# A change to a kernel

A Trainium2 kernel in Tile. Each change is traced through the code before it is run; then its result is given, and at the end why.

## The inputs

The reference program's inputs, by name, type and shape:

~~~text
x: float32 [8, 512, 512]
ctx_1024: float32 [8, 77, 512]
L0_xattn_Wq: float32 [512, 512]
L0_xattn_bq: float32 [512]
L0_xattn_Wk: float32 [512, 512]
L0_xattn_bk: float32 [512]
L0_xattn_Wv: float32 [512, 512]
L0_xattn_bv: float32 [512]
L0_xattn_Wo: float32 [512, 512]
L0_xattn_bo: float32 [512]
L0_ffn_ln1_weight: float32 [512]
L0_ffn_ln1_bias: float32 [512]
L0_ffn_ln2_weight: float32 [512]
L0_ffn_ln2_bias: float32 [512]
L0_ffn_qkv_weight: float32 [768, 512]
L0_ffn_proj_weight: float32 [512, 512]
L0_ffn_router_weight: float32 [512, 8]
L0_ffn_moe_w1: float32 [8, 512, 1024]
L0_ffn_moe_w2: float32 [8, 1024, 512]
~~~

## The kernel

This version passes the check below.

~~~python
from contextlib import ExitStack
import concourse.bass as bass
import concourse.tile as tile
from concourse import mybir
from concourse._compat import with_exitstack
from concourse.masks import make_identity
F32 = mybir.dt.float32
FR = mybir.dt.float32r
I32 = mybir.dt.int32
AF = mybir.ActivationFunctionType
ALU = mybir.AluOpType
AX = mybir.AxisListType
PSUM = bass.MemoryType.PSUM
DRAM = bass.MemoryType.DRAM
P = 128
D = 512
C = D // P
S = 8
L = 512
NB = L // P
NT = S * NB
SK = 77
HPC = 4
HK = HPC * SK
KCH = 103
KOFF = (0, 103, 205)
G = 4
QKV = 768
QH = QKV // 2
LATE = 32
SOON = 2
E = 8
F = 1024
FC = F // P
CAP = 1280
J = CAP // P
EPS = 1e-5
SCALE = 32.0 ** -0.5
NEG = -1.0e30
ZW = D + E
@with_exitstack
def xattn_moe_kernel(
    ctx: ExitStack,
    tc: tile.TileContext,
    x, ctxT, Wq, bq, Wk, bk, Wv, bv, Wo, bo,
    ln1w, ln1b, ln2w, ln2b, qkvT, projT, router, w1, w2, out,
):
    nc = tc.nc
    v, act, gp, pe = nc.vector, nc.scalar, nc.gpsimd, nc.tensor
    const = ctx.enter_context(tc.tile_pool(name="const", bufs=1))
    dram = ctx.enter_context(tc.tile_pool(name="dram", bufs=1, space=DRAM))
    zbuf = dram.tile([S * L, ZW], F32, name="zbuf")
    xbbuf = dram.tile([S * L, D], F32, name="xbbuf")
    obuf = dram.tile([S, P, C, 2, L], F32, name="obuf")
    vbuf = dram.tile([S, SK, 2, D], F32, name="vbuf")
    ident = const.tile([P, P], F32, name="ident")
    make_identity(nc, ident)
    ones_f = const.tile([P, P], F32, name="ones_f")
    gp.memset(ones_f, 1.0)
    ones = const.tile([P, P], FR, name="ones")
    v.tensor_copy(ones, ones_f)
    before_f = const.tile([P, P], F32, name="before_f")
    gp.affine_select(
        out=before_f, in_=ones_f, pattern=[[1, P]], compare_op=ALU.is_gt, fill=0.0,
        base=0, channel_multiplier=-1,
    )
    before = const.tile([P, P], FR, name="before")
    v.tensor_copy(before, before_f)
    mhalf = const.tile([P, 2, NB], F32, name="mhalf")
    gp.memset(mhalf, -0.5)
    vecs = []
    def vec(ap, name):
        t = const.tile([P, C], F32, name=name)
        vecs.append((t, ap))
        return t
    bq_s, bk_s = vec(bq, "bq_s"), vec(bk, "bk_s")
    l1w, l1b = vec(ln1w, "l1w"), vec(ln1b, "l1b")
    l2w, l2b = vec(ln2w, "l2w"), vec(ln2b, "l2b")
    gidx = const.tile([P, E * J], I32, name="gidx")
    sidx = const.tile([P, E * J], I32, name="sidx")
    cnt = const.tile([P, E], I32, name="cnt")
    def passes(out, hi_l, lo_l, hi_r, lo_r, first, last, pin=False):
        ins = pe.matmul(out, hi_l, hi_r, start=first, stop=False)
        if pin:
            tc.keep_in_program_order(ins)
        pe.matmul(out, hi_l, lo_r, start=False, stop=False)
        pe.matmul(out, lo_l, hi_r, start=False, stop=last)
    def split(hi, lo, src, hi_eng, lo_eng):
        (hi_eng.copy if hi_eng is act else hi_eng.tensor_copy)(hi, src)
        lo_eng.tensor_tensor(lo, src, hi, ALU.subtract)
    def minus_mean_r(pool, mv, r):
        t = pool.tile(list(r.shape), F32, name="nmr")
        gp.tensor_tensor(t, mv[:, :, 0:1].rearrange("p t o -> p (t o)"), r, ALU.mult)
        gp.tensor_scalar(t, t, -1.0, None, ALU.mult)
        return t
    def load_weight(raws, hi, lo, w, n, tag="raw"):
        for c in range(C):
            raw = raws.tile([P, QKV], F32, name="raw", tag=tag)
            nc.sync.dma_start(out=raw[:, 0:n], in_=w[c * P : (c + 1) * P, :])
            split(hi[:, c, :], lo[:, c, :], raw[:, 0:n], act, v)
    with ExitStack() as st1:
        px = st1.enter_context(tc.tile_pool(name="a_x", bufs=2))
        pxt = st1.enter_context(tc.tile_pool(name="a_xt", bufs=2))
        pwq = st1.enter_context(tc.tile_pool(name="a_wq", bufs=1))
        pkt = st1.enter_context(tc.tile_pool(name="a_kt", bufs=1))
        pd0 = st1.enter_context(tc.tile_pool(name="a_d0", bufs=1))
        wts = st1.enter_context(tc.tile_pool(name="a_w", bufs=1))
        ps_t = st1.enter_context(tc.tile_pool(name="a_ps_t", bufs=2, space=PSUM))
        wq_h = pwq.tile([P, C, D], FR, name="wq_h")
        wq_l = pwq.tile([P, C, D], FR, name="wq_l")
        identr = wts.tile([P, P], FR, name="identr")
        v.tensor_copy(identr, ident)
        cmask_f = wts.tile([P, HPC, SK], F32, name="cmask_f")
        gp.memset(cmask_f, 0.0)
        gp.affine_select(
            out=cmask_f, in_=cmask_f, pattern=[[0, HPC], [-1, SK]], compare_op=ALU.is_ge,
            fill=NEG, base=0, channel_multiplier=1,
        )
        cmask = wts.tile([P, HK], FR, name="cmask")
        v.tensor_copy(cmask, cmask_f.rearrange("p j k -> p (j k)"))
        bo_s = pkt.tile([P, D], F32, name="bo_s")
        kT = pkt.tile([P, C, S * SK], F32, name="kT")
        kdiag = [
            p.tile([P, 2, C, HPC, SK], FR, name=f"kdiag{i}") for i, p in enumerate((pd0, wts))
        ]
        vdiag = [
            p.tile([KCH, 2, 3, C, P], FR, name=f"vdiag{i}") for i, p in enumerate((pd0, wts))
        ]
        for t in kdiag:
            gp.memset(t.bitcast(F32), 0.0)
        for t in vdiag:
            gp.memset(t.bitcast(F32), 0.0)
        xs, xTs, qs, pTs, scs = {}, {}, {}, {}, {}
        def load_x(s):
            x4 = px.tile([P, NB, D], F32, name="x4")
            nc.sync.dma_start(
                out=x4, in_=x[s * L : (s + 1) * L, :].rearrange("(t p) d -> p t d", p=P)
            )
            xs[s] = [x4]
        def stats_x(s, t):
            if t == 0:
                xs[s].append(px.tile([P, NB, 2], F32, name="mv"))
            st = px.tile([P, 6], F32, name="st")
            v.bn_stats(st, xs[s][0][:, t, :])
            v.bn_aggr(xs[s][1][:, t, :], st)
        def norm_x(s):
            mv = xs[s].pop()
            r = px.tile([P, NB], F32, name="r")
            gp.tensor_scalar(r, mv[:, :, 1:2].rearrange("p t o -> p (t o)"), EPS, None, ALU.add)
            gp.tensor_tensor(r, r, mhalf[:, 0, :], ALU.pow)
            xs[s] += [r, minus_mean_r(px, mv, r)]
            xTs[s] = pxt.tile([P, 2, C, L], FR, name="xT")
        def transpose_x(s, t):
            x4, r, nmr = xs[s]
            xn = px.tile([P, D], F32, name="xn")
            gp.tensor_scalar(
                xn, x4[:, t, :], r[:, t : t + 1], nmr[:, t : t + 1], ALU.mult, ALU.add
            )
            tps = ps_t.tile([P, C, P], F32, name="tp")
            for c in range(C):
                pe.transpose(tps[:, c, :], xn[:, c * P : (c + 1) * P], ident)
            ts = slice(t * P, (t + 1) * P)
            split(xTs[s][:, 0, :, ts], xTs[s][:, 1, :, ts], tps, act, v)
            gp.tensor_tensor(x4[:, t, :], x4[:, t, :], bo_s, ALU.add)
            if t == NB - 1:
                nc.sync.dma_start(
                    out=xbbuf[s * L : (s + 1) * L, :].rearrange("(t p) d -> p t d", p=P), in_=x4
                )
        with ExitStack() as st0:
            kp = st0.enter_context(tc.tile_pool(name="k_w", bufs=1))
            kr = st0.enter_context(tc.tile_pool(name="k_r", bufs=4))
            kv2 = st0.enter_context(tc.tile_pool(name="k_v", bufs=2))
            ps_k = st0.enter_context(tc.tile_pool(name="k_ps", bufs=2, space=PSUM))
            ps_v = st0.enter_context(tc.tile_pool(name="k_psv", bufs=2, space=PSUM))
            wk_h = kp.tile([P, C, D], FR, name="wk_h")
            wk_l = kp.tile([P, C, D], FR, name="wk_l")
            ct_h = kp.tile([P, C, S * SK], FR, name="ct_h")
            ct_l = kp.tile([P, C, S * SK], FR, name="ct_l")
            wv_h = kp.tile([P, C, D], FR, name="wv_h")
            wv_l = kp.tile([P, C, D], FR, name="wv_l")
            def take(hi, lo, src, n, c):
                raw = kr.tile([P, S * SK], F32, name="raw")
                nc.sync.dma_start(out=raw[:, 0:n], in_=src[c * P : (c + 1) * P, :])
                split(hi[:, c, :], lo[:, c, :], raw[:, 0:n], act, v)
            for c in range(C):
                take(ct_h, ct_l, ctxT, S * SK, c)
                take(wk_h, wk_l, Wk, D, c)
            for c in range(C):
                take(wv_h, wv_l, Wv, D, c)
            for t, ap in vecs:
                nc.sync.dma_start(out=t, in_=ap)
            bv_s = kp.tile([P, D], F32, name="bv_s")
            nc.sync.dma_start(out=bv_s, in_=bv.partition_broadcast(P))
            nc.sync.dma_start(out=bo_s, in_=bo.partition_broadcast(P))
            load_x(0)
            for c in range(C):
                take(wq_h, wq_l, Wq, D, c)
            load_x(1)
            for m2 in range(C // 2):
                ms = (2 * m2, 2 * m2 + 1)
                kps = {m: ps_k.tile([P, 2, 512], F32, name="kps") for m in ms}
                for c in range(C):
                    for m in ms:
                        ws = slice(m * P, (m + 1) * P)
                        for h in range(2):
                            cols = slice(h * HK, (h + 1) * HK)
                            passes(
                                kps[m][:, h, 0:HK], wk_h[:, c, ws], wk_l[:, c, ws],
                                ct_h[:, c, cols], ct_l[:, c, cols], c == 0, c == C - 1,
                            )
                for m in ms:
                    act.activation(
                        kT[:, m, :].rearrange("p (h n) -> p h n", h=2), kps[m][:, :, 0:HK],
                        AF.Identity, bias=bk_s[:, m : m + 1],
                    )
            for s in range(S):
                vps = ps_v.tile([SK, D], F32, name="vps")
                ks = slice(s * SK, (s + 1) * SK)
                for c in range(C):
                    passes(
                        vps, ct_h[:, c, ks], ct_l[:, c, ks], wv_h[:, c, :], wv_l[:, c, :],
                        c == 0, c == C - 1,
                    )
                raw = kr.tile([P, S * SK], F32, name="raw")
                vf = raw[:SK, 0:D]
                v.tensor_tensor(vf, vps, bv_s[:SK, :], ALU.add)
                vr = kv2.tile([SK, 2, D], FR, name="vr")
                split(vr[:, 0, :], vr[:, 1, :], vf, act, gp)
                nc.sync.dma_start(out=vbuf[s], in_=vr.bitcast(F32))
        p5, p4, p2, p3 = (
            st1.enter_context(tc.tile_pool(name=f"a_{n}", bufs=n, reuse_waits="tile"))
            for n in (5, 4, 2, 3)
        )
        ps_s = st1.enter_context(tc.tile_pool(name="a_ps_s", bufs=2, space=PSUM, reuse_waits="tile"))
        ps_m = st1.enter_context(tc.tile_pool(name="a_ps_m", bufs=2, space=PSUM, reuse_waits="tile"))
        def keys(s, j):
            kd = kdiag[s % 2]
            rows = slice(32 * j, 32 * j + 32)
            split(
                kd[rows, 0, :, j, :], kd[rows, 1, :, j, :],
                kT[rows, :, s * SK : (s + 1) * SK], act, gp,
            )
        def values(s):
            vd = vdiag[s % 2]
            for i in range(3):
                for j in range(HPC):
                    own = max(KOFF[i], i * KCH)
                    a, b = max(own, j * SK), min(KOFF[i] + KCH, (j + 1) * SK)
                    if a < b:
                        for hl in range(2):
                            nc.sync.dma_start(
                                out=vd[a - KOFF[i] : b - KOFF[i], hl, i, :, 32 * j : 32 * j + 32]
                                .bitcast(F32),
                                in_=vbuf[s, a - j * SK : b - j * SK, hl, :].rearrange(
                                    "k (c d) -> k c d", c=C
                                )[:, :, 32 * j : 32 * j + 32],
                            )
        def queries(s, m):
            qps = ps_m.tile([P, L], F32, name="mm")
            ws = slice(m * P, (m + 1) * P)
            for c in range(C):
                passes(
                    qps, wq_h[:, c, ws], wq_l[:, c, ws], xTs[s][:, 0, c, :], xTs[s][:, 1, c, :],
                    c == 0, c == C - 1,
                )
            q = p5.tile([P, 2, L], FR, name="q")
            act.activation(q[:, 0, :], qps, AF.Identity, bias=bq_s[:, m : m + 1])
            v.scalar_tensor_tensor(
                q[:, 1, :], qps, bq_s[:, m : m + 1], q[:, 0, :], ALU.add, ALU.subtract
            )
            qs[s, m] = q
        def scores(s, c, tp):
            q, kd = qs[s, c], kdiag[s % 2]
            kc = [kd[:, hl, c, :, :].rearrange("p j k -> p (j k)") for hl in range(2)]
            sps = ps_s.tile([P, 2, 512], F32, name="sps")
            for k in range(2):
                t = 2 * tp + k
                ts = slice(t * P, (t + 1) * P)
                if t == 0:
                    pe.matmul(sps[:, k, 0:HK], identr, cmask, start=True, stop=False)
                passes(sps[:, k, 0:HK], q[:, 0, ts], q[:, 1, ts], kc[0], kc[1], t > 0, True)
            sv = sps[:, :, 0:HK].rearrange("p k (j n) -> p k j n", n=SK)
            mx = p3.tile([P, 2, HPC], F32, name="mx")
            v.tensor_reduce(mx, sv, AX.X, ALU.max)
            gp.tensor_scalar(mx, mx, -SCALE, None, ALU.mult)
            sc = p4.tile([P, 2, HPC, SK], F32, name="sc")
            sm = p4.tile([P, 2, HPC], F32, name="sm")
            for k in range(2):
                for j in range(HPC):
                    act.activation(
                        sc[:, k, j, :], sps[:, k, j * SK : (j + 1) * SK], AF.Exp,
                        bias=mx[:, k, j : j + 1], scale=SCALE,
                        accum_out=sm[:, k, j : j + 1] if tp else None,
                    )
            scs[s, c, tp] = sc, sm
        def normalise_p(s, c, tp):
            sc, sm = scs[s, c, tp]
            if tp == 0:
                v.tensor_reduce(sm, sc, AX.X, ALU.add)
            v.reciprocal(sm, sm)
            gp.tensor_tensor(
                sc, sc, sm.unsqueeze(3).to_broadcast([P, 2, HPC, SK]), ALU.mult
            )
        def transpose_p(s, c, tp):
            if tp == 0:
                pTs[s, c] = p2.tile([KCH, 2, 3, L], FR, name="pT")
            pT, sc = pTs[s, c], scs.pop((s, c, tp))[0]
            for k in range(2):
                t = 2 * tp + k
                scf = sc[:, k, :, :].rearrange("p j n -> p (j n)")
                tps = ps_t.tile([P, C, P], F32, name="tp")
                for i in range(3):
                    pe.transpose(tps[:KCH, i, :], scf[:, KOFF[i] : KOFF[i] + KCH], ident)
                ts = slice(t * P, (t + 1) * P)
                split(pT[:, 0, :, ts], pT[:, 1, :, ts], tps[:KCH, 0:3, :], act, v)
        def attend(s, c):
            pT, vd = pTs.pop((s, c)), vdiag[s % 2]
            ops = ps_m.tile([P, L], F32, name="mm")
            for i in range(3):
                passes(
                    ops, vd[:, 0, i, c, :], vd[:, 1, i, c, :], pT[:, 0, i, :], pT[:, 1, i, :],
                    i == 0, i == 2,
                )
            o = p3.tile([P, 2, L], FR, name="o")
            split(o[:, 0, :], o[:, 1, :], ops, act, v)
            nc.sync.dma_start(out=obuf[s, :, c, :, :], in_=o.bitcast(F32))
        def unit(h):
            return h // 8, h // 2 % 4, h % 2
        H = S * C * 2
        for h in range(-14, H + 3):
            if 0 <= h < H:
                scores(*unit(h))
            if 0 <= h - 1 < H:
                normalise_p(*unit(h - 1))
            if 0 <= h - 2 < H:
                transpose_p(*unit(h - 2))
            if 0 <= h - 3 < H and h % 2 == 0:
                attend(*unit(h - 3)[:2])
            for s in range(S):
                d = h - 8 * s
                if d == -14 and s > 1:
                    load_x(s)
                if -12 <= d < -8:
                    stats_x(s, d + 12)
                if d == -9:
                    norm_x(s)
                if -8 <= d < -4:
                    transpose_x(s, d + 8)
                if -6 <= d < -2:
                    keys(s, d + 6)
                if d == -3:
                    values(s)
                if d in (-4, -2, 0, 2):
                    queries(s, d // 2 + 2)
    with ExitStack() as st2:
        def pool(name, bufs, **kw):
            return st2.enter_context(
                tc.tile_pool(name=name, bufs=bufs, reuse_waits="tile", **kw)
            )
        p4 = pool("b_4", 4)
        pwo = pool("b_wo", 1)
        pwqkv = pool("b_wqkv", 1)
        pot = pool("b_ot", 2)
        pz = pool("b_z", 2)
        psm = pool("b_sm", 2)
        pres = pool("b_res", 10)
        pq = pool("b_q", 3)
        pkv = pool("b_kv", 2)
        p3 = pool("b_3", 3)
        wp = pool("b_w", 1)
        p1 = pool("b_1", 1)
        p2 = pool("b_2", 2)
        phid = pool("b_hid", 9)
        ps_t = pool("b_ps_t", 2, space=PSUM)
        ps_m = pool("b_ps_m", 4, space=PSUM)
        ps_r = pool("b_ps_r", 1, space=PSUM)
        ps_i = pool("b_ps_i", 1, space=PSUM)
        wo_h = pwo.tile([P, C, D], FR, name="wo_h")
        wo_l = pwo.tile([P, C, D], FR, name="wo_l")
        load_weight(p4, wo_h, wo_l, Wo, D, "pr")
        def in_columns(b):
            t = pz.tile([P, D], F32, name="z").rearrange("p (c n) -> p c n", c=C)
            v.tensor_copy(t, b.unsqueeze(2).to_broadcast([P, C, P]))
            return t
        bc = in_columns(l1b)
        wqkv_h = pwqkv.tile([P, C, QKV], FR, name="wqkv_h")
        wqkv_l = pwqkv.tile([P, C, QKV], FR, name="wqkv_l")
        bps = [ps_m.tile([P, D], F32, name="mm") for _ in range(2)]
        for c in range(C):
            raw = p4.tile([P, QKV], F32, name="raw", tag="pr")
            nc.sync.dma_start(out=raw, in_=qkvT[c * P : (c + 1) * P, :])
            act.activation(wqkv_h[:, c, :], raw, AF.Copy, scale=l1w[:, c : c + 1])
            v.scalar_tensor_tensor(
                wqkv_l[:, c, :], raw, l1w[:, c : c + 1], wqkv_h[:, c, :], ALU.mult, ALU.subtract
            )
            for h in range(2):
                pe.matmul(
                    bps[h][:, 0:QH], bc[:, c, :], raw[:, h * QH : (h + 1) * QH],
                    start=(c == 0), stop=(c == C - 1),
                )
        qb = pwqkv.tile([64, 2, QH], FR, name="qb")
        gp.memset(qb.bitcast(F32), 0.0)
        for h in range(2):
            hi = p4.tile([P, QH], FR, name="hi", tag="pr")
            v.tensor_copy(hi[0:64, :], bps[h][0:64, 0:QH])
            v.tensor_copy(qb[0:1, h, :], bps[h][0:1, 0:QH])
            v.tensor_tensor(qb[32:33, h, :], bps[h][32:33, 0:QH], hi[32:33, :], ALU.subtract)
        taken = wp.tile([P, E], FR, name="taken")
        gp.memset(taken.bitcast(F32), 0.0)
        idps = ps_i.tile([P, E * J], F32, name="idps")
        wpr_h = wp.tile([P, C, D], FR, name="wpr_h")
        wpr_l = wp.tile([P, C, D], FR, name="wpr_l")
        wrt = wp.tile([P, C, E], F32, name="wrt")
        rb = wp.tile([P, E], F32, name="rb")
        lsb = wp.tile([P, S, NB, E], F32, name="lsb")
        tok1 = wp.tile([P, S, NB], F32, name="tok1")
        first = wp.tile([P, NB, E], F32, name="first")
        ebase = wp.tile([P, NB, E], F32, name="ebase")
        col = wp.tile([P, P], F32, name="col")
        def prepare_later_steps():
            load_weight(p4, wpr_h, wpr_l, projT, D, "pr")
            nc.sync.dma_start(out=wrt, in_=router.rearrange("(c p) d -> p c d", p=P))
            bps = ps_r.tile([P, NB, E], F32, name="lps")
            bc = in_columns(l2b)
            for c in range(C):
                pe.matmul(
                    bps[:, 0, :], bc[:, c, :], wrt[:, c, :], start=(c == 0), stop=(c == C - 1)
                )
            v.tensor_copy(rb, bps[:, 0, :])
            for c in range(C):
                v.tensor_scalar(wrt[:, c, :], wrt[:, c, :], l2w[:, c : c + 1], None, ALU.mult)
            tok_i = wp.tile([P, S, NB], I32, name="tok_i")
            gp.iota(tok_i, pattern=[[L, S], [P, NB]], base=1, channel_multiplier=1)
            v.tensor_copy(tok1, tok_i)
            int8s = wp.tile([P, NB, E], I32, name="int8s")
            gp.iota(int8s, pattern=[[0, NB], [-1, E]], base=E, channel_multiplier=0)
            v.tensor_copy(first, int8s)
            v.tensor_scalar(ebase, first, -float(CAP), float(E * CAP), ALU.mult, ALU.add)
            col_i = wp.tile([P, P], I32, name="col_i")
            gp.iota(col_i, pattern=[[1, P]], base=0, channel_multiplier=0)
            v.tensor_copy(col, col_i)
        def transposed(src):
            tps = ps_t.tile([P, C, P], F32, name="tp")
            for c in range(C):
                ins = pe.transpose(tps[:, c, :], src[:, c * P : (c + 1) * P], ident)
                if c == 0:
                    tc.keep_in_program_order(ins)
            return tps
        HS = S // 2
        tiles = [(s, 0) for s in range(HS)]
        for t in range(NB - 1):
            for s in range(HS):
                tiles += [(HS + s, t), (s, t + 1)]
        tiles += [(HS + s, NB - 1) for s in range(HS)]
        def late(k):
            return LATE <= k
        kvs = {}
        ress, hids, zs, qs, scs, aos, z2s, mvs, rs = ({} for _ in range(9))
        def add_stats(key, k, ps, dst):
            if k % 2 == 0:
                mvs[key, k // 2] = psm.tile([P, 2, 2], F32, name=f"mv{key}")
            mv = mvs[key, k // 2][:, k % 2, :]
            if not late(k):
                v.scalar_tensor_tensor(
                    dst, ps, 1.0, dst, ALU.mult, ALU.add, accum_out=mv[:, 0:1]
                )
            else:
                pe.matmul(ps, ident, dst, start=False, stop=True)
                act.activation(dst, ps, AF.Copy, accum_out=mv[:, 0:1])
            v.tensor_scalar(mv[:, 0:1], mv[:, 0:1], -1.0 / D, None, ALU.mult)
            act.activation(ps, dst, AF.Square, bias=mv[:, 0:1], accum_out=mv[:, 1:2])
        def load(k):
            s, t = tiles[k]
            r0 = s * L + t * P
            res = pres.tile([P, D], F32, name="res")
            nc.sync.dma_start(out=res, in_=xbbuf[r0 : r0 + P, :])
            oT = pot.tile([P, C, 2, P], FR, name="oT")
            nc.sync.dma_start(out=oT.bitcast(F32), in_=obuf[s, :, :, :, t * P : (t + 1) * P])
            ress[k] = res, oT
        def cross_out(k):
            res, oT = ress[k]
            wps = ps_m.tile([P, D], F32, name="mm")
            for c in range(C):
                passes(
                    wps, oT[:, c, 0, :], oT[:, c, 1, :], wo_h[:, c, :], wo_l[:, c, :],
                    c == 0, c == C - 1 and not late(k), c == 0,
                )
            add_stats(1, k, wps, res)
        def norm1(u):
            mv = mvs.pop((1, u))
            var = mv[:, :, 1:2].rearrange("p t o -> p (t o)")
            r = psm.tile([P, 2, 2], F32, name="r")
            gp.tensor_scalar(r[:, 0, :], var, 1.0 / D, EPS, ALU.mult, ALU.add)
            gp.tensor_scalar(r[:, 1, :], var, (1.0 + EPS) / D, EPS * EPS, ALU.mult, ALU.add)
            gp.tensor_tensor(r, r, mhalf[:, :, 0:2], ALU.pow)
            nmr = psm.tile([P, 2, 2], F32, name="nmr1")
            mean = mv[:, :, 0:1].rearrange("p t o -> p o t")
            gp.tensor_tensor(nmr, r, mean.to_broadcast([P, 2, 2]), ALU.mult)
            rs[1, u] = r, nmr
        def norm_z(k):
            r, nmr = rs[1, k // 2]
            u = k % 2
            hid = phid.tile([P, D], F32, name="hid")
            z = pz.tile([P, D], F32, name="z")
            for i, dst in ((1, z), (0, hid)):
                act.activation(
                    dst, ress[k][0], AF.Identity, bias=nmr[:, i, u : u + 1],
                    scale=r[:, i, u : u + 1],
                )
            hids[k] = hid
            zs[k] = z
        def turn_z(k):
            hl = pz.tile([P, 2, C, P], FR, name="zThl")
            split(hl[:, 0], hl[:, 1], transposed(zs.pop(k)), act, v)
            zs[k] = hl
        def queries(k):
            s, t = tiles[k]
            hl = zs.pop(k)
            if s == 0:
                kvs[t] = pkv.tile([P, S, G, 64], F32, name="kv")
            q = pq.tile([P, G, 32, HPC], F32, name="q")
            for h in range(2):
                qps = ps_m.tile([P, D], F32, name="mm")
                cols = slice(h * QH, (h + 1) * QH)
                ins = pe.matmul(qps[:, 0:QH], ones[0:64, :], qb[:, h, :], start=True, stop=False)
                tc.keep_in_program_order(ins)
                for c in range(C):
                    passes(
                        qps[:, 0:QH], hl[:, 0, c, :], hl[:, 1, c, :],
                        wqkv_h[:, c, cols], wqkv_l[:, c, cols], False, c == C - 1,
                    )
                qv = qps[:, 0:QH].rearrange("p (g x) -> p g x", g=2)
                gs = slice(2 * h, 2 * h + 2)
                act.copy(
                    q[:, gs].rearrange("p g d j -> p g j d"),
                    qv[:, :, 0:128].rearrange("p g (j d) -> p g j d", d=32),
                )
                act.copy(kvs[t][:, s, gs, :], qv[:, :, 128:192])
            qs[k] = q
        def scores(k):
            s, t = tiles[k]
            n = s + 1
            q = qs.pop(k)
            sc = p3.tile([P, G, S, HPC], F32, name="sc")
            for g in range(G):
                pr = p4.tile([P, S, 32, HPC], F32, name="pr")
                gp.tensor_tensor(
                    pr[:, 0:n],
                    q[:, g].unsqueeze(1).to_broadcast([P, n, 32, HPC]),
                    kvs[t][:, 0:n, g, 0:32].unsqueeze(3).to_broadcast([P, n, 32, HPC]),
                    ALU.mult,
                )
                v.tensor_reduce(
                    sc[:, g, 0:n, :], pr[:, 0:n].rearrange("p n d j -> p n j d"), AX.X, ALU.add
                )
            scv = sc[:, :, 0:n, :]
            by_key = scv.rearrange("p g n j -> p g j n")
            mx = p2.tile([P, G, HPC], F32, name="mx")
            v.tensor_reduce(mx, by_key, AX.X, ALU.max)
            v.tensor_tensor(scv, scv, mx.unsqueeze(2).to_broadcast([P, G, n, HPC]), ALU.subtract)
            act.activation(scv, scv, AF.Exp, scale=SCALE)
            sm = p2.tile([P, G, HPC], F32, name="sm")
            v.tensor_reduce(sm, by_key, AX.X, ALU.add)
            v.reciprocal(sm, sm)
            v.tensor_tensor(scv, scv, sm.unsqueeze(2).to_broadcast([P, G, n, HPC]), ALU.mult)
            scs[k] = sc
        def attend(k):
            s, t = tiles[k]
            n = s + 1
            sc = scs.pop(k)
            ao = p2.tile([P, G, HPC, 32], F32, name="ao")
            for g in range(G):
                pr = p4.tile([P, S, HPC, 32], F32, name="pr")
                (v if g == 3 and n > 5 else gp).tensor_tensor(
                    pr[:, 0:n],
                    kvs[t][:, 0:n, g, 32:64].unsqueeze(2).to_broadcast([P, n, HPC, 32]),
                    sc[:, g, 0:n, :].unsqueeze(3).to_broadcast([P, n, HPC, 32]),
                    ALU.mult,
                )
                v.tensor_reduce(
                    ao[:, g], pr[:, 0:n].rearrange("p n j d -> p j d n"), AX.X, ALU.add
                )
            aos[k] = ao
        def turn_ao(k):
            ao = aos.pop(k)
            tps = ps_t.tile([P, C, P], F32, name="tp")
            for g in range(G):
                ins = pe.transpose(tps[:, g, :], ao[:, g].rearrange("p j d -> p (j d)"), ident)
                if g == 0:
                    tc.keep_in_program_order(ins)
            aT = p2.tile([P, 2, C, P], FR, name="aT")
            split(aT[:, 0], aT[:, 1], tps, act, v)
            aos[k] = aT
        def self_out(k):
            aT, hid, res = aos.pop(k), hids[k], ress.pop(k)[0]
            hps = ps_m.tile([P, D], F32, name="mm")
            for c in range(C):
                passes(
                    hps, aT[:, 0, c, :], aT[:, 1, c, :], wpr_h[:, c, :], wpr_l[:, c, :],
                    c == 0, c == C - 1 and not late(k), c == 0,
                )
            add_stats(2, k, hps, hid)
            gp.tensor_tensor(res, res, hid, ALU.add)
            s, t = tiles[k]
            r0 = s * L + t * P
            nc.sync.dma_start(out=out[r0 : r0 + P, :], in_=res)
        def norm2(u):
            mv = mvs.pop((2, u))
            r = psm.tile([P, 2], F32, name="r2")
            gp.tensor_scalar(
                r, mv[:, :, 1:2].rearrange("p t o -> p (t o)"), 1.0 / D, EPS, ALU.mult, ALU.add
            )
            gp.tensor_tensor(r, r, mhalf[:, 0, 0:2], ALU.pow)
            nmr = psm.tile([P, 2], F32, name="nmr2")
            gp.tensor_tensor(nmr, r, mv[:, :, 0:1].rearrange("p t o -> p (t o)"), ALU.mult)
            rs[2, u] = r, nmr
        def norm_z2(k):
            s, t = tiles[k]
            r, nmr = rs[2, k // 2]
            u = k % 2
            z = p2.tile([P, D], F32, name="z2")
            act.activation(
                z, hids.pop(k), AF.Identity, bias=nmr[:, u : u + 1], scale=r[:, u : u + 1]
            )
            r0 = s * L + t * P
            nc.sync.dma_start(out=zbuf[r0 : r0 + P, 0:D], in_=z)
            z2s[k] = z
        def turn_z2(k):
            zT = p2.tile([P, C, P], F32, name="zT")
            act.copy(zT, transposed(z2s.pop(k)))
            z2s[k] = zT
        def logits(k):
            s, t = tiles[k]
            zT = z2s.pop(k)
            lps = ps_r.tile([P, E], F32, name="lps")
            for c in range(C):
                ins = pe.matmul(
                    lps, zT[:, c, :], wrt[:, c, :], start=(c == 0), stop=(c == C - 1)
                )
                if c == 0:
                    tc.keep_in_program_order(ins)
            v.tensor_tensor(lsb[:, s, t, :], lps, rb, ALU.add)
        routed = {}
        def small(name, *shape):
            return p2.tile([P, NB, *shape], F32, name=name)
        def over_e(a):
            return a.unsqueeze(2).to_broadcast([P, NB, E])
        def route(s):
            lps = lsb[:, s]
            lg = small("lg", E)
            lmax = small("lmax")
            v.tensor_reduce(lmax, lps, AX.X, ALU.max)
            v.tensor_tensor(lg, lps, over_e(lmax), ALU.subtract)
            v.tensor_scalar(lg, lg, -104.0, None, ALU.max)
            cand, cmax = small("cand", E), small("cmax")
            oh = p2.tile([P, 2, NB, E], F32, name="oh")
            v.scalar_tensor_tensor(cand, lg, 0.0, first, ALU.is_equal, ALU.mult)
            v.tensor_reduce(cmax, cand, AX.X, ALU.max)
            v.tensor_tensor(oh[:, 0], cand, over_e(cmax), ALU.is_equal)
            v.scalar_tensor_tensor(lg, oh[:, 0], -1.0e6, lg, ALU.mult, ALU.add)
            m2 = small("m2")
            v.tensor_reduce(m2, lg, AX.X, ALU.max)
            v.tensor_tensor(cand, lg, over_e(m2), ALU.is_equal)
            v.tensor_tensor(cand, cand, first, ALU.mult)
            v.tensor_reduce(cmax, cand, AX.X, ALU.max)
            v.tensor_tensor(oh[:, 1], cand, over_e(cmax), ALU.is_equal)
            took = p2.tile([P, NB, E], FR, name="took")
            prev = p2.tile([P, NB, E], FR, name="prev")
            v.tensor_tensor(took, oh[:, 0], oh[:, 1], ALU.add)
            v.tensor_copy(prev[:, 0, :], taken)
            for t in range(1, NB):
                v.tensor_tensor(prev[:, t, :], prev[:, t - 1, :], took[:, t - 1, :], ALU.add)
            v.tensor_tensor(taken, prev[:, NB - 1, :], took[:, NB - 1, :], ALU.add)
            routed[s] = oh, m2, took, prev
        def places(s):
            oh, m2, took, prev = routed[s]
            mm = ps_m.tile([P, D], F32, name="mm")
            rflat = mm[:, 0 : NB * E]
            rps = rflat.rearrange("p (t e) -> p t e", e=E)
            pe.matmul(rflat, before, took.rearrange("p t e -> p (t e)"), start=True, stop=False)
            pe.matmul(rflat, ones, prev.rearrange("p t e -> p (t e)"), start=False, stop=True)
            full, place = small("full", E), small("place", E)
            v.tensor_scalar(full, rps, float(CAP), float(4 * E * CAP), ALU.is_ge, ALU.mult)
            v.tensor_tensor(place, rps, ebase, ALU.add)
            v.tensor_tensor(place, place, full, ALU.add)
            tmp = p2.tile([P, 2, NB, E], F32, name="tmp")
            v.tensor_tensor(tmp, oh, place.unsqueeze(1).to_broadcast([P, 2, NB, E]), ALU.mult)
            pl = p2.tile([P, 2, NB], F32, name="pl")
            v.tensor_reduce(pl, tmp, AX.X, ALU.add)
            pl_i = p2.tile([P, 2, NB], I32, name="pl_i")
            v.tensor_copy(pl_i, pl)
            at_i = p2.tile([P, 2, 2, NB], I32, name="at_i")
            v.tensor_scalar(at_i[:, 0], pl_i, P - 1, None, ALU.bitwise_and)
            v.tensor_scalar(at_i[:, 1], pl_i, 7, None, ALU.logical_shift_right)
            at = p2.tile([P, 2, 2, NB], F32, name="at")
            v.tensor_copy(at, at_i)
            e2, pk = small("e2"), p2.tile([P, 2, NB], F32, name="pk")
            act.activation(e2, m2, AF.Exp)
            den = small("den")
            v.tensor_scalar(den, e2, 1.0, None, ALU.add)
            v.reciprocal(pk[:, 0, :], den)
            v.tensor_tensor(pk[:, 1, :], e2, pk[:, 0, :], ALU.mult)
            weighted = p2.tile([P, 2, NB, E], F32, name="weighted")
            v.tensor_tensor(
                weighted, oh, pk.unsqueeze(3).to_broadcast([P, 2, NB, E]), ALU.mult
            )
            wexp = small("wexp", E)
            v.tensor_tensor(wexp, weighted[:, 0], weighted[:, 1], ALU.add)
            nc.sync.dma_start(
                out=zbuf[s * L : (s + 1) * L, D:ZW].rearrange("(t p) e -> p t e", p=P), in_=wexp
            )
            routed[s] = at
        def slots(s, k):
            at = routed[s]
            to_row = p2.tile([P, NB, P], FR, name="to_row")
            for t in range(NB):
                v.tensor_scalar(
                    to_row[:, t, :], col, at[:, 0, k, t : t + 1], tok1[:, s, t : t + 1],
                    ALU.is_equal, ALU.mult,
                )
            to_tile = p2.tile([P, NB, E * J], FR, name="to_tile")
            v.tensor_tensor(
                to_tile, at[:, 1, k, :].unsqueeze(2).to_broadcast([P, NB, E * J]),
                col[:, 0 : E * J].unsqueeze(1).to_broadcast([P, NB, E * J]), ALU.is_equal,
            )
            for t in range(NB):
                pe.matmul(
                    idps, to_row[:, t, :], to_tile[:, t, :],
                    start=(s == 0 and k == 0 and t == 0),
                    stop=(s == S - 1 and k == 1 and t == NB - 1),
                )
        for i in range(-6, NT + 11):
            def at_lag(f, lag):
                if 0 <= i + lag < NT:
                    f(i + lag)
            def at_pair(f, lag):
                if 0 <= i + lag < NT and (i + lag) % 2 == 1:
                    f((i + lag) // 2)
            def at_batch(f, lag):
                if 0 <= i + lag < NT and tiles[i + lag][1] == NB - 1:
                    f(tiles[i + lag][0])
            def at_z2(f, lag):
                for k in range(NT):
                    if k + lag - (SOON if k >= NT - 4 else 0) == i:
                        f(k)
            at_lag(load, 6)
            if i == -2:
                prepare_later_steps()
            at_lag(turn_ao, -2)
            at_lag(turn_z, 1)
            at_lag(cross_out, 5)
            at_z2(turn_z2, 6)
            at_lag(queries, 1)
            at_lag(scores, 0)
            at_lag(self_out, -2)
            at_batch(route, -7)
            at_z2(logits, 6)
            at_batch(places, -8)
            at_batch(lambda s: slots(s, 0), -9)
            at_batch(lambda s: slots(s, 1), -10)
            at_lag(attend, -1)
            at_pair(norm1, 5)
            at_pair(norm2, -2)
            at_lag(norm_z, 2)
            at_z2(norm_z2, 5)
        cps = ps_r.tile([P, E], F32, name="lps")
        pe.matmul(cps, ones, taken, start=True, stop=True)
        v.tensor_copy(cnt, cps)
        ids = p1.tile([P, E * J], F32, name="ids")
        none = p1.tile([P, E * J], F32, name="none")
        v.tensor_scalar(ids, idps, -1.0, None, ALU.add)
        v.tensor_scalar(none, ids, 0.0, float(2 * S * L), ALU.is_lt, ALU.mult)
        v.tensor_tensor(none, none, ids, ALU.add)
        v.tensor_copy(sidx, none)
        v.tensor_scalar(ids, ids, 0.0, None, ALU.max)
        v.tensor_copy(gidx, ids)
    with ExitStack() as st3:
        def pool(name, bufs, **kw):
            return st3.enter_context(
                tc.tile_pool(name=name, bufs=bufs, reuse_waits="tile", **kw)
            )
        p1 = pool("c_1", 1)
        raws = pool("c_r", 3)
        wsets = [[pool(f"c_w{i}{n}", 1) for n in range(4)] for i in range(2)]
        px = pool("c_x", 1)
        p2 = pool("c_2", 2)
        p4 = pool("c_4", 4)
        ps_t = pool("c_ps_t", 2, space=PSUM)
        ps_h = pool("c_ps_h", 2, space=PSUM)
        ps_y = pool("c_ps_y", 4, space=PSUM)
        NP = 2 * P
        counts = [
            nc.values_load(
                cnt[0:1, e : e + 1], min_val=0, max_val=S * L,
                skip_runtime_bounds_check_because="a count of tokens",
            )
            for e in range(E)
        ]
        zg = [p1.tile([P, 2, ZW], F32, name=f"zg{i}") for i in range(3)]
        xe = [px.tile([P, 2, C, NP], FR, name=f"xe{i}") for i in range(3)]
        def place_of(e, g):
            return 2 if g % 2 else (e + g // 2) % 2 if g == 0 else e % 2
        def gather(e, g):
            for i in range(2):
                c0 = e * J + 2 * g + i
                gp.indirect_dma_start(
                    out=zg[place_of(e, g)][:, i, :], out_offset=None, in_=zbuf[:, :],
                    in_offset=bass.IndirectOffsetOnAxis(ap=gidx[:, c0 : c0 + 1], axis=0),
                )
        def prepare(e, g):
            src, dst = zg[place_of(e, g)], xe[place_of(e, g)]
            f = p1.tile([P, C, NP], F32, name="xf")
            for c2 in range(2):
                tps = ps_t.tile([P, 2, NP], F32, name="tp")
                for k in range(2):
                    c = 2 * c2 + k
                    for i in range(2):
                        ins = pe.transpose(
                            tps[:, k, i * P : (i + 1) * P], src[:, i, c * P : (c + 1) * P], ident
                        )
                        if c + i == 0:
                            tc.keep_in_program_order(ins)
                    act.activation(
                        f[:, c, :], tps[:, k, :], AF.Identity,
                        bias=l2b[:, c : c + 1], scale=l2w[:, c : c + 1],
                    )
                cs = slice(2 * c2, 2 * c2 + 2)
                split(dst[:, 0, cs, :], dst[:, 1, cs, :], f[:, cs, :], v, gp)
        def load_weights(e):
            wpool = wsets[e % 2]
            w1h = wpool[0].tile([P, FC, C, P], FR, name="w1h")
            w1l = wpool[1].tile([P, FC, C, P], FR, name="w1l")
            w2h = wpool[2].tile([P, FC, D], FR, name="w2h")
            w2l = wpool[3].tile([P, FC, D], FR, name="w2l")
            w1v = w1[e].rearrange("(c p) f -> p c f", p=P)
            def kept(ins):
                if e > 0:
                    tc.keep_in_program_order(ins)
            def steps():
                for f in range(FC):
                    raw = raws.tile([P, C, P], F32, name="raw")
                    nc.sync.dma_start(out=raw, in_=w1v[:, :, f * P : (f + 1) * P])
                    kept(act.copy(w1h[:, f], raw))
                    v.tensor_tensor(w1l[:, f], raw, w1h[:, f], ALU.subtract)
                    yield
                for f in range(FC):
                    raw = raws.tile([P, D], F32, name="raw")
                    nc.sync.dma_start(out=raw, in_=w2[e, f * P : (f + 1) * P, :])
                    kept(act.copy(w2h[:, f], raw))
                    (v if e > 0 else gp).tensor_tensor(w2l[:, f], raw, w2h[:, f], ALU.subtract)
                    yield
            return (w1h, w1l, w2h, w2l), steps()
        def pair(e, g, ws, ahead, steps=()):
            steps = iter(steps)
            w1h, w1l, w2h, w2l = ws
            z, xs = zg[place_of(e, g)], xe[place_of(e, g)]
            rg = p2.tile([P, 2, D], F32, name="rg")
            for i in range(2):
                c0 = e * J + 2 * g + i
                gp.indirect_dma_start(
                    out=rg[:, i, :], out_offset=None, in_=out[:, :],
                    in_offset=bass.IndirectOffsetOnAxis(ap=gidx[:, c0 : c0 + 1], axis=0),
                )
            hs = []
            for f2 in range(FC // 2):
                hps = ps_h.tile([P, 2, NP], F32, name="hps")
                for k in range(2):
                    f = 2 * f2 + k
                    for c in range(C):
                        passes(
                            hps[:, k, :], w1h[:, f, c, :], w1l[:, f, c, :],
                            xs[:, 0, c, :], xs[:, 1, c, :], c == 0, c == C - 1,
                        )
                hf = p2.tile([P, 2, NP], F32, name="hf")
                tc.keep_in_program_order(act.activation(hf, hps, AF.Gelu_apprx_tanh))
                h = p4.tile([P, 2, 2, NP], FR, name="h")
                split(h[:, 0], h[:, 1], hf, v, v)
                hs.append(h)
                next(steps, None)
            for eg in ahead:
                prepare(*eg)
            for _ in range(FC // 2):
                next(steps, None)
            ys = [ps_y.tile([P, D], F32, name="yps") for _ in range(2)]
            for i in range(2):
                cs = slice(i * P, (i + 1) * P)
                for f in range(FC):
                    h, k = hs[f // 2], f % 2
                    passes(
                        ys[i], h[:, 0, k, cs], h[:, 1, k, cs], w2h[:, f, :], w2l[:, f, :],
                        f == 0, f == FC - 1,
                    )
            for i in range(2):
                c0 = e * J + 2 * g + i
                v.scalar_tensor_tensor(
                    rg[:, i, :], ys[i], z[:, i, D + e : D + e + 1], rg[:, i, :],
                    ALU.mult, ALU.add,
                )
                gp.indirect_dma_start(
                    out=out[:, :],
                    out_offset=bass.IndirectOffsetOnAxis(ap=sidx[:, c0 : c0 + 1], axis=0),
                    in_=rg[:, i, :], in_offset=None,
                    bounds_check=S * L - 1, oob_is_err=False,
                )
        def single(e, g, ws):
            w1h, w1l, w2h, w2l = ws
            z, xs = zg[place_of(e, g)], xe[place_of(e, g)]
            c0 = e * J + 2 * g
            rg = p2.tile([P, 2, D], F32, name="rg")
            gp.indirect_dma_start(
                out=rg[:, 0, :], out_offset=None, in_=out[:, :],
                in_offset=bass.IndirectOffsetOnAxis(ap=gidx[:, c0 : c0 + 1], axis=0),
            )
            hps = [ps_y.tile([P, D], F32, name="yps") for _ in range(2)]
            hfs = [p2.tile([P, C, P], F32, name="hf") for _ in range(2)]
            hs = [p4.tile([P, 2, C, P], FR, name="h") for _ in range(2)]
            ys = ps_y.tile([P, D], F32, name="yps")
            def fc1(k, cs):
                for c in cs:
                    fs = slice(C * k, C * k + C)
                    passes(
                        hps[k], xs[:, 0, c, 0:P], xs[:, 1, c, 0:P],
                        w1h[:, fs, c, :], w1l[:, fs, c, :], c == 0, c == C - 1, True,
                    )
            def turn(k):
                tps = ps_t.tile([P, C, P], F32, name="tp")
                for c in range(C):
                    ins = pe.transpose(tps[:, c, :], hfs[k][:, c, :], ident)
                    if c == 0:
                        tc.keep_in_program_order(ins)
                split(hs[k][:, 0], hs[k][:, 1], tps, act, v)
            def fc2(k, cs):
                for c in cs:
                    f = C * k + c
                    passes(
                        ys, hs[k][:, 0, c, :], hs[k][:, 1, c, :], w2h[:, f, :], w2l[:, f, :],
                        f == 0, f == FC - 1, True,
                    )
            fc1(0, range(C))
            act.activation(hfs[0].rearrange("p c n -> p (c n)"), hps[0], AF.Gelu_apprx_tanh)
            fc1(1, range(2))
            turn(0)
            fc1(1, range(2, C))
            act.activation(hfs[1].rearrange("p c n -> p (c n)"), hps[1], AF.Gelu_apprx_tanh)
            fc2(0, range(3))
            turn(1)
            fc2(0, range(3, C))
            fc2(1, range(C))
            v.scalar_tensor_tensor(
                rg[:, 0, :], ys, z[:, 0, D + e : D + e + 1], rg[:, 0, :], ALU.mult, ALU.add
            )
            gp.indirect_dma_start(
                out=out[:, :],
                out_offset=bass.IndirectOffsetOnAxis(ap=sidx[:, c0 : c0 + 1], axis=0),
                in_=rg[:, 0, :], in_offset=None,
                bounds_check=S * L - 1, oob_is_err=False,
            )
        ws, steps = load_weights(0)
        for _ in steps:
            pass
        gather(0, 0)
        prepare(0, 0)
        for e in range(E):
            gather(e, 1)
            nxt, steps = load_weights(e + 1) if e + 1 < E else (None, ())
            pair(e, 0, ws, [(e, 1)], steps)
            gather(e, 2)
            if e + 1 < E:
                gather(e + 1, 0)
            pair(e, 1, ws, [(e, 2)] + ([(e + 1, 0)] if e + 1 < E else []), steps)
            for g in range(2, J // 2):
                with tc.If(counts[e] > g * NP + P) as full:
                    more = g + 1 < J // 2
                    if more:
                        gather(e, g + 1)
                    pair(e, g, ws, [(e, g + 1)] if more else [])
                with full.Else():
                    with tc.If(counts[e] > g * NP):
                        single(e, g, ws)
            ws = nxt
def kernel(**inputs):
    import numpy as _np
    import concourse.bacc as _bacc
    from concourse.bass_utils import run_bass_kernel_spmd as _run
    a = {n: _np.asarray(t) for n, t in inputs.items()}
    def chunks(t):
        return t.reshape(C, P).T
    X, N = "L0_xattn_", "L0_ffn_"
    given = [
        ("x", a["x"].reshape(S * L, D)),
        ("ctxT", a["ctx_1024"].reshape(S * SK, D).T),
        ("Wq", a[X + "Wq"]), ("bq", chunks(a[X + "bq"])),
        ("Wk", a[X + "Wk"]), ("bk", chunks(a[X + "bk"])),
        ("Wv", a[X + "Wv"]), ("bv", a[X + "bv"]),
        ("Wo", a[X + "Wo"]), ("bo", a[X + "bo"]),
        ("ln1w", chunks(a[N + "ln1_weight"])), ("ln1b", chunks(a[N + "ln1_bias"])),
        ("ln2w", chunks(a[N + "ln2_weight"])), ("ln2b", chunks(a[N + "ln2_bias"])),
        ("qkvT", a[N + "qkv_weight"].T), ("projT", a[N + "proj_weight"].T),
        ("router", a[N + "router_weight"]),
        ("w1", a[N + "moe_w1"]), ("w2", a[N + "moe_w2"]),
    ]
    nc = _bacc.Bacc("TRN2", target_bir_lowering=False, num_devices=1)
    arrays, args = {}, []
    for name, t in given:
        t = _np.ascontiguousarray(t)
        arrays[f"in_{name}_dram"] = t
        args.append(
            nc.dram_tensor(f"in_{name}_dram", t.shape, F32, kind="ExternalInput").ap()
        )
    args.append(nc.dram_tensor("out_dram", (S * L, D), F32, kind="ExternalOutput").ap())
    with tile.TileContext(nc, schedule_with_timeline_sim=True) as tc:
        xattn_moe_kernel(tc, *args)
    r = _run(nc, [arrays], core_ids=[0])
    return r.results[0]["out_dram"].reshape(S, L, D)
~~~

## The check

Each version is built for the chip and then run in the instruction-level simulator with its race detector on. The run must end, and the outputs must be finite and agree with the reference within bounds. A version can fail by a data race, a semaphore race, a deadlock, NaN or inf, wrong values, a read of memory that it has not written, or a refusal by the build. The simulator fills memory that was never written with NaN and refuses most reads of bytes that still belong to an earlier tile. Tile gives a tile its slot at its first write; tiles of one tag take their slots in the order in which the code first writes them, while other ready work may be reordered; a deadlock over slots is found when the kernel is built.

## Change 1, to the kernel above

~~~diff
--- before.py
+++ after.py
@@ -27,8 +27,7 @@
 G = 4
 QKV = 768
 QH = QKV // 2
-LATE = 32
-SOON = 2
+LAGS = dict(ao=2, z=-1, cross=-5, z2=4, q=-1, sc=0, so=2, route=4, log=4, pl=5, s0=6, s1=6, at=1, n1=-5, n2=2, nz=-2, nz2=3, load=-6, soon=0)
 E = 8
 F = 1024
 FC = F // P
@@ -452,21 +451,13 @@
             for s in range(HS):
                 tiles += [(HS + s, t), (s, t + 1)]
         tiles += [(HS + s, NB - 1) for s in range(HS)]
-        def late(k):
-            return LATE <= k
         kvs = {}
         ress, hids, zs, qs, scs, aos, z2s, mvs, rs = ({} for _ in range(9))
         def add_stats(key, k, ps, dst):
             if k % 2 == 0:
                 mvs[key, k // 2] = psm.tile([P, 2, 2], F32, name=f"mv{key}")
             mv = mvs[key, k // 2][:, k % 2, :]
-            if not late(k):
-                v.scalar_tensor_tensor(
-                    dst, ps, 1.0, dst, ALU.mult, ALU.add, accum_out=mv[:, 0:1]
-                )
-            else:
-                pe.matmul(ps, ident, dst, start=False, stop=True)
-                act.activation(dst, ps, AF.Copy, accum_out=mv[:, 0:1])
+            v.scalar_tensor_tensor(dst, ps, 1.0, dst, ALU.mult, ALU.add, accum_out=mv[:, 0:1])
             v.tensor_scalar(mv[:, 0:1], mv[:, 0:1], -1.0 / D, None, ALU.mult)
             act.activation(ps, dst, AF.Square, bias=mv[:, 0:1], accum_out=mv[:, 1:2])
         def load(k):
@@ -483,7 +474,7 @@
             for c in range(C):
                 passes(
                     wps, oT[:, c, 0, :], oT[:, c, 1, :], wo_h[:, c, :], wo_l[:, c, :],
-                    c == 0, c == C - 1 and not late(k), c == 0,
+                    c == 0, c == C - 1, c == 0,
                 )
             add_stats(1, k, wps, res)
         def norm1(u):
@@ -597,7 +588,7 @@
             for c in range(C):
                 passes(
                     hps, aT[:, 0, c, :], aT[:, 1, c, :], wpr_h[:, c, :], wpr_l[:, c, :],
-                    c == 0, c == C - 1 and not late(k), c == 0,
+                    c == 0, c == C - 1, c == 0,
                 )
             add_stats(2, k, hps, hid)
             gp.tensor_tensor(res, res, hid, ALU.add)
@@ -739,30 +730,31 @@
             def at_batch(f, lag):
                 if 0 <= i + lag < NT and tiles[i + lag][1] == NB - 1:
                     f(tiles[i + lag][0])
+            g = LAGS
             def at_z2(f, lag):
                 for k in range(NT):
-                    if k + lag - (SOON if k >= NT - 4 else 0) == i:
+                    if k + lag - (g["soon"] if k >= NT - 4 else 0) == i:
                         f(k)
-            at_lag(load, 6)
+            at_lag(load, -g["load"])
             if i == -2:
                 prepare_later_steps()
-            at_lag(turn_ao, -2)
-            at_lag(turn_z, 1)
-            at_lag(cross_out, 5)
-            at_z2(turn_z2, 6)
-            at_lag(queries, 1)
-            at_lag(scores, 0)
-            at_lag(self_out, -2)
-            at_batch(route, -7)
-            at_z2(logits, 6)
-            at_batch(places, -8)
-            at_batch(lambda s: slots(s, 0), -9)
-            at_batch(lambda s: slots(s, 1), -10)
-            at_lag(attend, -1)
-            at_pair(norm1, 5)
-            at_pair(norm2, -2)
-            at_lag(norm_z, 2)
-            at_z2(norm_z2, 5)
+            at_lag(turn_ao, -g["ao"])
+            at_lag(turn_z, -g["z"])
+            at_lag(cross_out, -g["cross"])
+            at_z2(turn_z2, g["z2"])
+            at_lag(queries, -g["q"])
+            at_lag(scores, -g["sc"])
+            at_lag(self_out, -g["so"])
+            at_z2(logits, g["log"])
+            at_batch(route, -g["route"])
+            at_batch(places, -g["pl"])
+            at_batch(lambda s: slots(s, 0), -g["s0"])
+            at_batch(lambda s: slots(s, 1), -g["s1"])
+            at_lag(attend, -g["at"])
+            at_pair(norm1, -g["n1"])
+            at_pair(norm2, -g["n2"])
+            at_lag(norm_z, -g["nz"])
+            at_z2(norm_z2, g["nz2"])
         cps = ps_r.tile([P, E], F32, name="lps")
         pe.matmul(cps, ones, taken, start=True, stop=True)
         v.tensor_copy(cnt, cps)
~~~

### Trace

1. The diff, hunk by hunk.
 - Constants: `LATE` and `SOON` go and the dict `LAGS` comes. No buffer is touched.
 - `add_stats`: the `late(k)` branch goes. This concerns the `mm` PSUM tiles, `res`/`hid` and `mv1`/`mv2`.
 - `cross_out` and `self_out`: the `stop` flag of the last matmul on an `mm` tile.
 - The driver loop: `g = LAGS`, and every lag is read from it. `logits` moves in front of `route`. The lags of `turn_z2`, `logits`, `norm_z2`, `route`, `places` and `slots` may differ. Tags concerned include `z2`, `zT`, `tp`, `lps`, `hid`, `r2`, `nmr2`, `oh`, `took`, `prev`, `m2`, `at`, `to_row`, `to_tile`, and the single tiles `lsb`, `taken`, `idps`.

2. Does removing `late` change any instruction? NT = S * NB = 8 * 4 = 32, so k runs 0 to 31. The old test was `LATE <= k` with LATE = 32, false for every k. The identity matmul with `start=False` was therefore never emitted, and `c == C - 1 and not late(k)` was always `c == C - 1`. The instructions stay the same: `v.scalar_tensor_tensor(dst, ps, 1.0, dst, ...)` reads one PSUM tensor and one SBUF tensor, within the Trainium skill's limit of one PSUM tensor input on VectorE.

3. Names. Are `LATE`, `SOON` or `late` still used? `late(` stood in `add_stats`, `cross_out` and `self_out`, all edited; `SOON` stood only in `at_z2`, edited. Keys read are load, ao, z, cross, z2, q, sc, so, log, route, pl, s0, s1, at, n1, n2, nz, nz2, soon; all are in the dict. Does `g` shadow anything? The helpers `scores`, `attend` and `turn_ao` bind their own `for g in range(G)`; `gather`, `prepare`, `pair` and `single` take `g` as a parameter; the last stage rebinds it with `for g in range(2, J // 2)`. `at_z2` is called at once in each trip, while `g` is still the dict.

4. Signs. `at_lag(load, -g["load"])` gives 6; turn_ao -2; turn_z 1; cross_out 5; queries 1; scores 0; self_out -2; attend -1; norm1 5; norm2 -2; norm_z 2. All equal the old numbers. The new ones are turn_z2 and logits at k+4 (were k+6, and k+4 for k >= 28), norm_z2 at k+3 (was k+5, and k+3 for the last four), route at k+4 (7), places at k+5 (8), and slots 0 and 1 both at k+6 (9, 10).

5. Is `rs[2, u]` there when `norm_z2(k)` wants it? `at_pair(norm2, -2)` fires when i-2 is odd, with u = (i-2)//2.
 - k=0: norm2(0) at i=3, norm_z2(0) at i=3, and `at_pair(norm2...)` stands before `at_z2(norm_z2...)`.
 - k=1: norm_z2 at 4.
 - k=16: norm2(8) at i=19, norm_z2(16) at 19.
 - k=31: norm2(15) at 33, norm_z2(31) at 34.
 The statistics for u=0 come from self_out(0) at i=2 and self_out(1) at i=3, earlier in the trip than norm2. Even k has no slack left, but the order holds.

6. `hids.pop(k)` in norm_z2 against its other user. `self_out(k)` runs at k+2 and reads `hids[k]`, including `gp.tensor_tensor(res, res, hid, ALU.add)`. The pop at k+3 is later, and neither writes `hid` after it. Slots: `hid` is born at k-2 and dies at k+3, six live against nine buffers.

7. `z2` and `zT`: z2(k) is written at the end of trip k+3 and transposed in trip k+4, before z2(k+1) is made; one is live of two. `turn_z2` makes `zT`, and `logits` in the same trip reads it. `r2` for u=0 is written at 3 and last read at 4; the next is written at 5.

8. The riskiest place: route reads `lsb[:, s]`, written by `v.tensor_tensor(lsb[:, s, t, :], lps, rb, ALU.add)`. Which k ends a batch? The list gives (0,3) at index 21, then 23, 25, 27 for s=1..3, and 28..31 for s=4..7. Batch 0: logits(21) at i=25 and route(0) at i=25. Had the old line order stayed, route would have read an unwritten row; the new text has `at_z2(logits, g["log"])` before `at_batch(route, -g["route"])`. Batch 4: both at 32. Batch 7: both at 35. Each batch's lower t rows have a lower index and are written earlier.

9. Two buffers under consecutive batches. route(4) at 32, route(5) at 33, places(4) at 33, route(6) at 34. At trip 33 `oh`, `took`, `prev` and `m2` hold batches 4 and 5; places(4) frees 4 before route(6) writes. `at`: places(4) at 33, places(5) at 34, slots(4,0) and slots(4,1) at 34, places(6) at 35. Two are live at most and the oldest is done before the third write. The old spacing had slots(4,1) after places(6) in the same trip, so this part became looser.
 `routed[s]` is a tuple until places(s) and `at` from then on; slots comes a trip later.

10. Could pinned PE instructions now close a cycle? Pinned in trip i are the first instructions of turn_ao, turn_z, cross_out, turn_z2, queries, self_out and logits. turn_z2(i-4) needs z2 from trip i-1, written by ScalarE from norm2 of trip i-1 or earlier: nothing later in the text. It takes a `tp` slot; earlier `tp` tiles are emptied by their own `split` or `act.copy`. `lps` has one buffer, read by the add directly after it; the one from `prepare_later_steps` at i=-2 is copied to `rb` there. The `mm` tile of `places` waits for `took` and `prev` of the preceding trip, and later cross_out tiles wait behind it, but route depends on earlier logits, route and places calls. All edges point backward.

11. `idps` accumulation. `start=(s == 0 and k == 0 and t == 0)` occurs at trip 27 in slots(0,0), first by order s=0..7. slots(s,1) directly follows slots(s,0); the stop is in slots(7,1) at 31+6 = 37. Only these matmuls write the tile from `ps_i`, so no other start clears its bits. `to_row` and `to_tile` have two buffers and are used up within each call.

12. Ends of the loop. `range(-6, NT + 11)` reaches 42, and the last call is at 37. `taken` is final at trip 35, before `pe.matmul(cps, ones, taken, ...)`. The zbuf columns D:ZW are written in places(7) at 36, columns 0:D at 34, both before the gathers of the last stage. Trips 38 to 42 are empty.

13. Space and dtypes: no tile, pool or shape is new. `lsb` is read by VectorE after VectorE wrote it in the same trip; the Trainium skill says such a pair needs a semaphore, and Tile, which tracks this read after write, supplies it.

14. Weighing. The removed branch was dead, the unmoved lags keep their values, and every moved stage still stands after its producer. The tightest new access is the read of `lsb[:, s]` in `route` in the trip of the last `logits`; it is closed by the moved line `at_z2(logits, g["log"])`. Second is norm_z2 for even k, closed by norm2 standing first. Remaining doubt is over slot order in the scheduler, where no backward edge was found. The forecast is a pass.

Verdict before the run: it passes the check (chance of passing: 93 in 100).

### Result

The version passed the check.

## Why change 1 passed

A near version read memory that it had not written, or went out of bounds:

~~~text
RuntimeError: Attempt to read data for sbuf tensor lsb_4531 (id: 484) accessed memory that's potentially conflicting with
  - q_3691 (line 265, id: 402)
~~~

From that version to this one:

~~~diff
--- before.py
+++ after.py
@@ -746,6 +746,6 @@
             at_lag(scores, -g["sc"])
             at_lag(self_out, -g["so"])
+            at_z2(logits, g["log"])
             at_batch(route, -g["route"])
-            at_z2(logits, g["log"])
             at_batch(places, -g["pl"])
             at_batch(lambda s: slots(s, 0), -g["s0"])
~~~

The riskiest place is `route`, which reads `lps = lsb[:, s]`, four rows of `lsb` filled by `logits` with `v.tensor_tensor(lsb[:, s, t, :], lps, rb, ALU.add)`. The new lags `route=4` and `log=4` put both in one trip for a batch's last tile: tile 21 for batch 0, so trip 25. Only the text order inside the trip then decides, since Tile derives a read-after-write from the order in which the code issues the accesses. Here `at_z2(logits, g["log"])` stands before `at_batch(route, -g["route"])`.

The near version differs in that order alone. There `route(0)` is traced before `logits(21)`, so the row for t = 3 has no writer yet. The message names a read of `lsb` whose bytes conflict with `q`. `lsb` is a one-buffer tile of the second stage, so the other tile is likely the first stage's `q`, whose memory was reused.

In the kernel before the change `route` also stood first. It was protected by distance: tile 21 had `logits` in trip 27 and `route` in trip 28. For tiles 28 to 31 the distance was three trips, as `SOON` took two off.

The deciding rule, for most reads a tile's bytes must be written in code order before they are read, comes from the code and the message.

On a chip. No chip run of this version is shown, and a pass in the simulator leaves that open.

The trace in hindsight. The forecast was right. Step 8 decided it: it recounted the last tiles of the batches (21, 23, 25, 27, then 28 to 31), found `logits` and `route` in the same trip, and predicted the unwritten row that the near version's message shows. Step 5 rightly found another same-trip pair, `norm2` before `norm_z2` for even k. The pass settles, for the simulator and the build, the slot-order doubt left in steps 10 and 14: no deadlock was found.

To carry over. When a software pipeline's lags are shortened, list each producer and consumer that now share a trip and check that the producer's call stands first in the loop body, counting from the last tile that completes the batch.
